# A change to a kernel

A Trainium2 kernel in raw Bass. Each change is traced through the code before it is run; then its result is given, and at the end why.

## The inputs

From the reference program:

~~~python
kernel_name = 'mk_gnn_preln_d2_gnn_r8_4f386d'
_drawn_inputs = setup_inputs
def setup_inputs(seed: int=0):
    np.random.seed(seed)
    _w = jnp.asarray
    def _rec_inputs():
        import jax
        import jax.numpy as jnp
        _gk = jax.random.key(seed)
        x = -0.0005121 + 1.001 * jax.random.normal(jax.random.fold_in(_gk, 1), (12500, 32), jnp.float32)
        src = jax.random.randint(jax.random.fold_in(_gk, 2), (400000,), 0, 12500, jnp.int32)
        dst = jax.random.randint(jax.random.fold_in(_gk, 3), (400000,), 0, 12500, jnp.int32)
        _o = jnp.argsort(dst, stable=True)
        src = src[_o]
        dst = dst[_o]
        edge_attr_32 = -9.77346e-05 + 0.999888 * jax.random.normal(jax.random.fold_in(_gk, 12), (400000, 32), jnp.float32)
        node_vec1 = jax.random.uniform(jax.random.fold_in(_gk, 13), (12500, 1), jnp.float32, 0.0, 0.999991)
        node_vec1_n2 = jax.random.uniform(jax.random.fold_in(_gk, 14), (12500, 1), jnp.float32, 0.0, 0.999991)
        return (x, src, dst, edge_attr_32, node_vec1, node_vec1_n2)
    x, src, dst, edge_attr_32, node_vec1, node_vec1_n2 = _rec_inputs()
    def _L0_gnn_setup():
        import jax, jax.numpy as jnp
        import numpy as np
        N_NODES = 12500
        N_EDGES = 200000
        D_FEAT = 32
        key = jax.random.key(seed)
        k1, k2, k3, k4, k5 = jax.random.split(key, 5)
        src_feats = jax.random.normal(k1, (N_NODES, D_FEAT), dtype=jnp.float32)
        cj = jax.random.uniform(k2, (N_NODES, 1), dtype=jnp.float32)
        ci = jax.random.uniform(k3, (N_NODES, 1), dtype=jnp.float32)
        src_idx = jax.random.randint(k4, (N_EDGES,), 0, N_NODES, dtype=jnp.int32)
        dst_idx = jax.random.randint(k5, (N_EDGES,), 0, N_NODES, dtype=jnp.int32)
        return {'src_feats': src_feats, 'cj': cj, 'ci': ci, 'src_idx': src_idx, 'dst_idx': dst_idx}
    _L0_gnn_all = _L0_gnn_setup()
    _L0_gnn_in = {k: v for k, v in _L0_gnn_all.items() if k in ()}
    del _L0_gnn_all
    def _L1_gnn_setup():
        import jax, jax.numpy as jnp
        import numpy as np
        N_NODES = 6250
        N_EDGES = 200000
        D_FEAT = 32
        key = jax.random.key(seed)
        k1, k2, k3, k4 = jax.random.split(key, 4)
        node_feat = jax.random.normal(k1, (N_NODES, D_FEAT), dtype=jnp.float32)
        edge_feat = jax.random.normal(k2, (N_EDGES, D_FEAT), dtype=jnp.float32)
        eps = jnp.zeros((1,), dtype=jnp.float32)
        src = jax.random.randint(k3, (N_EDGES,), 0, N_NODES, dtype=jnp.int64)
        dst = jax.random.randint(k4, (N_EDGES,), 0, N_NODES, dtype=jnp.int64)
        return {'node_feat': node_feat, 'edge_feat': edge_feat, 'eps': eps, 'src': src, 'dst': dst}
    _L1_gnn_all = _L1_gnn_setup()
    _L1_gnn_in = {k: v for k, v in _L1_gnn_all.items() if k in ('eps',)}
    del _L1_gnn_all
    return {'x': x, 'src': src, 'dst': dst, 'edge_attr_32': edge_attr_32, 'node_vec1': node_vec1, 'node_vec1_n2': node_vec1_n2, 'L1_gnn_eps': _L1_gnn_in['eps']}
def setup_inputs(seed=0):
    import zlib
    import numpy as np
    out = dict(_drawn_inputs(seed))
    spreads = {}
    factors = {}
    for name, (base, spread) in spreads.items():
        noise = np.random.default_rng([zlib.crc32(name.encode()), seed]).standard_normal(out[name].shape)
        drawn = base * np.exp(spread * noise) if base else spread * noise
        out[name] = jnp.asarray(drawn.astype(out[name].dtype))
    for name, factor in factors.items():
        out[name] = (out[name] * factor).astype(out[name].dtype)
    return out
~~~

## The kernel

This version passes the check below. Parts that the changes do not touch are left out, as marked.

~~~python
import concourse.bass as bass
from concourse import mybir
from contextlib import ExitStack
F32 = mybir.dt.float32
I32 = mybir.dt.int32
F16 = mybir.dt.float16
BF16 = mybir.dt.bfloat16
ALU = mybir.AluOpType
ACT = mybir.ActivationFunctionType
AX = mybir.AxisListType.X
LN_EPS = 1e-5
def gnn_two_layers(nc, x, src, dst, edge_attr, node_vec1, node_vec1_n2, eps, out):
    N, F = x.shape
# ... lines 14 to 21 stand in the diff
    assert E == NS * SUPER and NS % SLOTS == 1 and 3 < NS <= P
    WINDOW = 128
    NP = 125
    C = N // NP
    CHUNKS = 4
    CC = C // CHUNKS
    assert N == NP * C and C == CHUNKS * CC
    WINDOWS = -(-N // WINDOW)
    ACC = N + WINDOW
    LAYERS = 2
    S = 3
    J = 5
    G = C // J
    GC = CC // J
# ... lines 36 to 46 stand in the diff
    def freed(s):
        return s + 1
    src_v = src.rearrange("(r j) -> r j", j=TILES)
    attr_v = edge_attr.rearrange("(r j) f -> r (j f)", j=TILES)
    src_pv = src.rearrange("(s p j) -> p s j", p=P, j=TILES)
    dst_pv = dst.rearrange("(s p j) -> p s j", p=P, j=TILES)
    x_v = x.rearrange("(p c) f -> p c f", c=C)
    out_v = out.rearrange("(p c) f -> p c f", c=C)
    cj_v = node_vec1.rearrange("(p c) o -> p (c o)", c=C)
    ci_v = node_vec1_n2.rearrange("(p c) o -> p (c o)", c=C)
    tables = [nc.dram_tensor(f"table{l}", (N, F), F32, kind="Internal").ap() for l in range(LAYERS)]
    tables_v = [t.rearrange("(p c) f -> p c f", c=C) for t in tables]
    ctx = ExitStack()
    with ctx:
        def sb(name, shape, dt=F32):
            return ctx.enter_context(nc.sbuf_tensor(name, shape, dt))
        def pb(name, shape, dt=F32):
            return ctx.enter_context(nc.psum_tensor(name, shape, dt))
        def sem(name):
            return ctx.enter_context(nc.semaphore(name))
        ident = sb("ident", [P, P])
        ident16 = sb("ident16", [P, P], F16)
        join = sb("join", [F * S, F])
# ... lines 70 to 75 stand in the diff
        xs = sb("xs", [NP, C, F])
        centered = sb("centered", [NP, C, F])
        squares = sb("squares", [NP, CC, F])
        sums = sb("sums", [NP, C])
        mean = sb("mean", [NP, C])
        sumsq = sb("sumsq", [NP, C])
        std = sb("std", [NP, C])
        rstd = sb("rstd", [NP, C])
        cj = sb("cj", [NP, C])
# ... lines 85 to 100 stand in the diff
        any_beyond = sb("any_beyond", [P, 1])
        any_beyond_i = sb("any_beyond_i", [P, 1], I32)
        src_i = sb("src_i", [P, SLOTS, TILES], I32)
# ... lines 104 to 124 stand in the diff
            pair = candidates[0:NP, 2 * (k % 2):2 * (k % 2) + 2, :].rearrange("p b n -> p (b n)")
            return pair[:, 0:CC * F].rearrange("p (c f) -> p c f", f=F)
        def per_layer(name):
            return [sem(f"{name}{l}") for l in range(LAYERS)]
        def per_slot(name):
            return [[sem(f"{name}{l}_{k}") for k in range(SLOTS)] for l in range(LAYERS)]
        x_loaded = [sem(f"x_loaded{k}") for k in range(CHUNKS)]
        small_loaded = sem("small_loaded")
        src_pe_loaded = sem("src_pe_loaded")
        dst_loaded = sem("dst_loaded")
        pool_steps = sem("pool_steps")
        gathers_begun = sem("gathers_begun")
        consts_ready = sem("consts_ready")
        ln_eps_ready = sem("ln_eps_ready")
        dve_steps = sem("dve_steps")
        var_ready = sem("var_ready")
        std_ready = sem("std_ready")
        table_ready = sem("table_ready")
        table_stored = per_layer("table_stored")
        parts_ready = sem("parts_ready")
        src_key_ready = sem("src_key_ready")
        ends_ready = sem("ends_ready")
        ends_turned = sem("ends_turned")
        spread_ready = sem("spread_ready")
        base_spread = sem("base_spread")
        flag_ready = sem("flag_ready")
        loaded = per_slot("loaded")
# ... lines 152 to 157 stand in the diff
        rows_added = sem("rows_added")
        message1_ready = per_layer("message1_ready")
        message1_left = per_layer("message1_left")
        message2_ready = per_layer("message2_ready")
        messages_ready = per_layer("messages_ready")
        agg_ready = per_layer("agg_ready")
        acc_zeroed = sem("acc_zeroed")
        acc_added = per_layer("acc_added")
        acc_final = sem("acc_final")
        nodes_ready = sem("nodes_ready")
        nodes_used = sem("nodes_used")
        result_ready = sem("result_ready")
        out_stored = sem("out_stored")
        far_loaded = per_layer("far_loaded")
        far_gathered = per_layer("far_gathered")
        far_steps = per_layer("far_steps")
        far_added_rows = sem("far_added_rows")
        far_message1 = per_layer("far_message1")
        far_left = per_layer("far_left")
        far_message2 = per_layer("far_message2")
        far_messages = per_layer("far_messages")
        far_key_ready = per_layer("far_key_ready")
        far_onehot = per_layer("far_onehot")
        far_agg = per_layer("far_agg")
        far_added = per_layer("far_added")
        block = ctx.enter_context(nc.Block())
        def chunk(k):
            return slice(k * CC, (k + 1) * CC)
        def per_node(t, k):
            return t[:, chunk(k)].unsqueeze(2).to_broadcast([NP, CC, F])
        def edge_rows(s):
            return bass.ds(s * P, P)
        def over_supertiles(eng, step):
            step(0, 0, 0, 2)
            with eng.Fori(0, (NS - 3) // 2) as i:
                step(2 * i + 1, 1, i, 2)
                step(2 * i + 2, 0, i + 1, 2)
            step(NS - 2, 1, (NS - 3) // 2, 1)
            step(NS - 1, 0, (NS - 1) // 2, 0)
        def spread_beyond(eng):
            eng.wait_ge(flag_ready, 1)
            return eng.value_load(any_beyond_i[0:1, 0:1], min_val=0, max_val=1)
        def summed(l, slot):
            return (rows if l == 0 else attr)[:, slot, :, :].rearrange("p j f -> p (j f)")
        @block.sync
        def _(sp):
            for k in range(CHUNKS):
                sp.dma_start(xs[:, chunk(k), :], x_v[:, chunk(k), :]).then_inc(x_loaded[k], 16)
# ... lines 206 to 212 stand in the diff
                    sp.dma_start(attr[:, slot, :, :].rearrange("p j f -> p (j f)"),
                                 attr_v[edge_rows(s), :]).then_inc(landed, 16)
            for l in range(LAYERS):
                def step(s, slot, use, left):
                    sp.wait_ge(messages_ready[l], freed(s))
                    load(l, s, slot, loaded[l][slot])
                    if l == 0 and isinstance(s, int) and s == 0:
                        sp.dma_start(dst_all, dst_pv).then_inc(dst_loaded, 16)
                over_supertiles(sp, step)
                sp.wait_ge(messages_ready[l], done(NS - 1))
                with sp.If(spread_beyond(sp) > 0):
                    with sp.Fori(0, NS) as s:
                        sp.wait_ge(far_added[l], s * WINDOWS + 1)
                        load(l, s, 0, far_loaded[l])
                    sp.wait_ge(far_added[l], NS * WINDOWS + 1)
        @block.gpsimd
        def _(pool):
            pool.memset(ln_eps[:], LN_EPS).then_inc(ln_eps_ready, 1)
            pool.memset(ident[:], 0.0).then_inc(pool_steps, 1)
            pool.memset(join[:], 1.0).then_inc(pool_steps, 1)
            pool.iota(iota_sb[:], pattern=[[1, WINDOW]], base=0, channel_multiplier=0,
                      allow_small_or_imprecise_dtypes=True).then_inc(consts_ready, 1)
            pool.iota(window_start[:], pattern=[[WINDOW, WINDOWS]], base=0, channel_multiplier=0,
# ... lines 236 to 241 stand in the diff
            pool.affine_select(out=join[:], in_=join[:], compare_op=ALU.is_ge, fill=0.0, base=0,
                               pattern=[[-S, F]], channel_multiplier=1).then_inc(pool_steps, 1)
            pool.wait_ge(pool_steps, 3)
            pool.affine_select(out=join[:], in_=join[:], compare_op=ALU.is_ge, fill=0.0, base=S - 1,
                               pattern=[[S, F]], channel_multiplier=-1).then_inc(consts_ready, 1)
            def gather(l, slot, tiles, landed):
                pool.sem_inc(gathers_begun, 1)
                for j in range(tiles):
                    pool.indirect_dma_start(
                        rows[:, slot, j, :], None, tables[l],
                        bass.IndirectOffsetOnAxis(ap=src_i[:, slot, j:j + 1], axis=0),
                    ).then_inc(landed, 16)
            for l in range(LAYERS):
                if l == 1:
                    pool.wait_ge(nodes_ready, CHUNKS)
                pool.memset(acc[:], 0.0).then_inc(acc_zeroed, 1)
                def step(s, slot, use, left):
# ... lines 259 to 265 stand in the diff
                        pool.wait_ge(far_loaded[l], 16 * LOADS[l] * (s + 1))
                        gather(l, 0, TILES, far_gathered[l])
# ... lines 268 to 273 stand in the diff
                                     scale=1.0 / F).then_inc(std_ready, 1)
            def first_part(l, slot, ready):
                nc.scalar.activation(message[:, slot, :, 0], summed(l, slot),
                                     ACT.Copy if l == 0 else ACT.Relu).then_inc(ready, 1)
            def second_part(l, slot, ready):
                nc.scalar.activation(message[:, slot, :, 1], summed(l, slot), ACT.Copy).then_inc(ready, 1)
            for l in range(LAYERS):
                deviation(l, 0)
                for k in range(CHUNKS):
                    if k + 1 < CHUNKS:
# ... lines 284 to 292 stand in the diff
                    first_part(l, slot, message1_ready[l])
                    act.wait_ge(message1_left[l], s + 1)
                    second_part(l, slot, message2_ready[l])
                over_supertiles(act, step)
                with act.If(spread_beyond(act) > 0):
                    with act.Fori(0, NS) as s:
                        if l == 0:
                            act.wait_ge(far_gathered[l], 16 * TILES * (s + 1))
                        else:
                            act.wait_ge(far_added_rows, s + 1)
                        first_part(l, 0, far_message1[l])
                        act.wait_ge(far_left[l], s + 1)
                        second_part(l, 0, far_message2[l])
            for k in range(CHUNKS):
                act.wait_ge(result_ready, k + 1)
                act.dma_start(out_v[:, chunk(k), :], xs[:, chunk(k), :]).then_inc(out_stored, 16)
# ... lines 309 to 315 stand in the diff
            pe.wait_ge(spread_ready, 2)
            for k in range(2):
                nc.tensor.matmul(spread_ps[k], spread[:, k, :], ident[0:NS, 0:NS], start=True,
                                 stop=True).then_inc(base_spread, 1)
            def products(slot, out_ps, finished):
                for j in range(TILES):
                    last = nc.tensor.matmul(out_ps, message[:, slot, j * F:(j + 1) * F, :].rearrange("p f s -> p (f s)"),
                                            dst_onehot[:, slot, j, :], start=(j == 0), stop=(j == TILES - 1))
# ... lines 324 to 339 stand in the diff
                pe.wait_ge(nodes_used, 1 if l == 0 else 1 + CHUNKS)
                keys(0, 0)
                keys(1, 1)
                pe.wait_ge(parts_ready, (l + 1) * CHUNKS)
                candidate_rows(0, 0)
                def step(s, slot, use, left):
                    if left == 2:
                        keys(s + 2, slot)
                    if left >= 1:
                        pe.wait_ge(picked_ready[l], s + 1)
                        candidate_rows(s + 1, 1 - slot)
                    pe.wait_ge(messages_ready[l], done(s))
                    products(slot, agg[slot], agg_ready[l])
                over_supertiles(pe, step)
                with pe.If(spread_beyond(pe) > 0):
                    with pe.Fori(0, NS) as s:
                        with pe.Fori(0, WINDOWS) as w:
                            pe.wait_ge(far_messages[l], s + 1)
                            pe.wait_ge(far_onehot[l], s * WINDOWS + w + 1)
                            pe.wait_ge(far_added[l], s * WINDOWS + w + 1)
                            products(0, agg[0], far_agg[l])
                pe.wait_ge(acc_final, l + 1)
                for k in range(CHUNKS):
                    pe.wait_ge(nodes_used, max(1, l * CHUNKS + k))
                    for c in range(CC):
                        node = k * CC + c
                        last = nc.tensor.matmul(nodes_in(k)[:, c, :], acc[:, node:node + C * (NP - 1) + 1:C],
                                                join[:], start=True, stop=True)
                    last.then_inc(nodes_ready, 1)
        @block.vector
        def _(dve):
            steps = [0]
            def link(ins):
                steps[0] += 1
                ins.then_inc(dve_steps, 1)
                dve.wait_ge(dve_steps, steps[0])
            def center(l, k):
                link(nc.vector.reduce_sum(sums[:, chunk(k)], xs[:, chunk(k), :], AX))
                link(nc.vector.tensor_scalar(mean[:, chunk(k)], sums[:, chunk(k)], 1.0 / F, None, ALU.mult))
                link(nc.vector.tensor_tensor(centered[:, chunk(k), :], xs[:, chunk(k), :], per_node(mean, k), ALU.subtract))
                link(nc.vector.tensor_tensor(squares[:], centered[:, chunk(k), :], centered[:, chunk(k), :], ALU.mult))
                nc.vector.reduce_sum(sumsq[:, chunk(k)], squares[:], AX).then_inc(var_ready, 1)
                dve.wait_ge(var_ready, l * CHUNKS + k + 1)
            def table_rows(l, k):
                dve.wait_ge(std_ready, l * CHUNKS + k + 1)
                link(nc.vector.reciprocal(rstd[:, chunk(k)], std[:, chunk(k)]))
                if l == 0:
                    link(nc.vector.tensor_tensor(rstd[:, chunk(k)], rstd[:, chunk(k)], cj[:, chunk(k)], ALU.mult))
                nc.vector.scalar_tensor_tensor(centered[:, chunk(k), :], centered[:, chunk(k), :], 0.0,
                                               per_node(rstd, k), ALU.max, ALU.mult).then_inc(table_ready, 1)
            def table_parts(l):
                dve.wait_ge(table_ready, (l + 1) * CHUNKS)
                for k in range(CHUNKS):
                    part = [parts_v[:, k * GC:(k + 1) * GC, :, :, i] for i in range(S)]
                    whole = centered[:, chunk(k), :].rearrange("p (g j) f -> p g j f", j=J)
                    left = squares[:].rearrange("p (g j) f -> p g j f", j=J)
                    link(nc.vector.tensor_copy(part[0], whole))
                    link(nc.vector.tensor_tensor(left, whole, part[0], ALU.subtract))
                    link(nc.vector.tensor_copy(part[1], left))
                    nc.vector.tensor_tensor(part[2], left, part[1], ALU.subtract).then_inc(parts_ready, 1)
                    dve.wait_ge(parts_ready, l * CHUNKS + k + 1)
            for l in range(LAYERS):
                dve.sem_inc(messages_ready[l], SLOTS)
            dve.wait_ge(x_loaded[0], 16)
            center(0, 0)
            for k in range(CHUNKS):
                if k == 0:
                    dve.wait_ge(small_loaded, 48)
                if k + 1 < CHUNKS:
                    dve.wait_ge(x_loaded[k + 1], 16)
# ... lines 410 to 420 stand in the diff
            link(nc.vector.tensor_scalar(scaled, col_of, 1.0 / J, 0.5 / J - 0.5, ALU.mult, ALU.add))
            link(nc.vector.tensor_scalar(group_of, scaled, ROUND, ROUND, ALU.add, ALU.subtract))
            link(nc.vector.scalar_tensor_tensor(col_of, group_of, -float(J), col_of, ALU.mult, ALU.add))
# ... lines 424 to 431 stand in the diff
            nc.vector.tensor_reduce(ends[:, 1, :], dst_all, AX, ALU.max).then_inc(ends_ready, 1)
# ... lines 433 to 442 stand in the diff
            link(nc.vector.reduce_max(any_beyond[:], spread_ps[1], AX))
            nc.vector.tensor_copy(any_beyond_i[:], any_beyond[:]).then_inc(flag_ready, 1)
            dve.sem_inc(nodes_used, 1)
            link(nc.vector.tensor_scalar(base1[:], base[:], 1.0, None, ALU.add))
            link(nc.vector.tensor_tensor(key[:], dst_all, base[:].unsqueeze(2).to_broadcast([P, NS, TILES]), ALU.subtract))
# ... lines 448 to 455 stand in the diff
                def dst_onehots(slot, keys):
                    return nc.vector.tensor_tensor(
                        dst_onehot[:, slot, :, :], iota.unsqueeze(1).to_broadcast([P, TILES, WINDOW]),
                        keys.unsqueeze(2).to_broadcast([P, TILES, WINDOW]), ALU.is_equal)
                def add_rows(slot, added):
                    nc.vector.tensor_tensor(attr[:, slot, :, :], attr[:, slot, :, :], rows[:, slot, :, :],
                                            ALU.add).then_inc(added, 1)
                def after_first_part(slot, ready):
                    if l == 0:
                        nc.vector.tensor_tensor(summed(l, slot), summed(l, slot), message[:, slot, :, 0],
                                                ALU.subtract).then_inc(ready, 1)
                    else:
                        nc.vector.scalar_tensor_tensor(summed(l, slot), summed(l, slot), 0.0, message[:, slot, :, 0],
                                                       ALU.max, ALU.subtract).then_inc(ready, 1)
                def third_part(slot, ready):
                    nc.vector.tensor_tensor(message[:, slot, :, 2], summed(l, slot), message[:, slot, :, 1],
                                            ALU.subtract).then_inc(ready, 1)
                def add_window(s, slot):
                    first = dve.value_load(base_i[0:1, bass.ds(s, 1)], min_val=0, max_val=N - 1)
                    dve.wait_ge(agg_ready[l], s + 1)
                    dve.wait_ge(acc_added[l], s + 1)
                    window = acc[:, bass.ds(first, WINDOW)]
                    nc.vector.tensor_tensor(window, window, agg[slot], ALU.add).then_inc(acc_added[l], 1)
                src_onehots(0, 0)
                dve.wait_ge(acc_zeroed, l + 1)
                dve.sem_inc(acc_added[l], 1)
                def step(s, slot, use, left):
# ... lines 483 to 500 stand in the diff
                    if not (isinstance(s, int) and s == 0):
                        add_window(s - 1, 1 - slot)
                    dve.wait_ge(message2_ready[l], s + 1)
                    third_part(slot, messages_ready[l])
                over_supertiles(dve, step)
                add_window(NS - 1, 0)
                dve.wait_ge(acc_added[l], NS + 1)
                with dve.If(spread_beyond(dve) > 0):
                    dve.sem_inc(far_added[l], 1)
                    with dve.Fori(0, NS) as s:
                        if l == 0:
                            dve.wait_ge(far_gathered[l], 16 * TILES * (s + 1))
                        else:
# ... lines 514 to 522 stand in the diff
                        dve.wait_ge(far_message2[l], s + 1)
                        third_part(0, far_messages[l])
# ... lines 525 to 534 stand in the diff
                            nc.vector.tensor_tensor(window, window, agg[0], ALU.add).then_inc(far_added[l], 1)
                    dve.wait_ge(far_added[l], NS * WINDOWS + 1)
                dve.sem_inc(acc_final, 1)
                def read_nodes(k):
                    dve.wait_ge(nodes_ready, l * CHUNKS + k + 1)
                if l == 0:
                    def x1(k):
                        read_nodes(k)
                        nc.vector.tensor_tensor(squares[:], nodes_in(k), per_node(ci, k), ALU.mult).then_inc(nodes_used, 1)
                        dve.wait_ge(nodes_used, k + 2)
                        link(nc.vector.tensor_tensor(xs[:, chunk(k), :], xs[:, chunk(k), :], squares[:], ALU.add))
                        center(1, k)
                    dve.wait_ge(table_stored[0], 16 * CHUNKS)
                    x1(0)
                    for k in range(CHUNKS):
                        if k + 1 < CHUNKS:
                            x1(k + 1)
                        table_rows(1, k)
                    table_parts(1)
                    link(nc.vector.scalar_tensor_tensor(xs[:], centered[:], eps1[:, 0:1], xs[:], ALU.mult, ALU.add))
                else:
                    for k in range(CHUNKS):
                        read_nodes(k)
                        nc.vector.tensor_tensor(xs[:, chunk(k), :], xs[:, chunk(k), :], nodes_in(k),
                                                ALU.add).then_inc(nodes_used, 1)
                        dve.wait_ge(nodes_used, CHUNKS + k + 2)
                        dve.sem_inc(result_ready, 1)
_INS = ['x', 'src', 'dst', 'edge_attr_32', 'node_vec1', 'node_vec1_n2', 'L1_gnn_eps']
def kernel(**inputs):
    import numpy as np
    import concourse.bacc as bacc
    from concourse.bass_utils import run_bass_kernel_spmd
# ... lines 567 to 576 left out
~~~

## The check

Each version is built for the chip and then run in the instruction-level simulator with its race detector on. The run must end, and the outputs must be finite and agree with the reference within bounds. A version can fail by a data race, a semaphore race, a deadlock, NaN or inf, wrong values, a read of memory that it has not written, or a refusal by the build. The simulator fills memory that was never written with NaN and refuses most reads of bytes that still belong to an earlier tile.

## Change 1, to the kernel above

~~~diff
--- before.py
+++ after.py
@@ -14,8 +14,9 @@
     E = src.shape[0]
     P = 128
     TILES = 25
-    PT = 4
-    GT = TILES - PT
+    PT = [5, 4]
+    PTMAX = max(PT)
+    GT = [TILES - n for n in PT]
     SUPER = P * TILES
     NS = E // SUPER
     SLOTS = 2
@@ -36,11 +37,13 @@
     assert C == G * J and CC == GC * J
     WIDE = F * S * J
     BATCH = 4
-    BATCHES = G // BATCH
-    assert G == BATCHES * BATCH
+    ACT_BATCHES = 2
+    DVE_BATCHES = G // BATCH - ACT_BATCHES
+    DVE_GROUPS = DVE_BATCHES * BATCH
+    assert G % BATCH == 0
     MIDDLE = G // 2
     ROUND = 1.5 * 2.0 ** 23
-    GATHERED = 16 * GT
+    GATHERED = [16 * n for n in GT]
     LOADS = [1, 2]
     def done(s):
         return s + SLOTS + 1
@@ -70,6 +73,8 @@
         iota_sb = sb("iota_sb", [P, WINDOW])
         window_start = sb("window_start", [P, WINDOWS])
         group_key = sb("group_key", [NP, G])
+        less_group_key = sb("less_group_key", [NP, G])
+        one = sb("one", [P, 1])
         ln_eps = sb("ln_eps", [P, 1])
         eps_in = sb("eps_in", [NP, 1])
         eps1 = sb("eps1", [NP, 1])
@@ -85,16 +90,10 @@
         ci = sb("ci", [NP, C])
         parts = sb("parts", [NP, G * WIDE], BF16)
         parts_v = parts[:].rearrange("p (g f s j) -> p g j f s", f=F, s=S, j=J)
-        src_pe = sb("src_pe", [P, NS, PT], I32)
-        src_key = sb("src_key", [P, NS * PT], F16)
-        member = sb("member", [P, NS * PT, J], BF16)
+        src_key = sb("src_key", [P, NS * PTMAX], F16)
+        member = sb("member", [P, NS * PTMAX, J], BF16)
         key = sb("key", [P, NS, TILES])
         dst_all = key[:].bitcast(I32)
-        ends = sb("ends", [P, 2, NS])
-        ends_of = sb("ends_of", [NS, 2])
-        span = sb("span", [NS, 1])
-        beyond = sb("beyond", [NS, 1])
-        spread = sb("spread", [NS, 2, P])
         base = sb("base", [P, NS])
         base1 = sb("base1", [P, NS])
         base_i = sb("base_i", [P, NS], I32)
@@ -104,21 +103,29 @@
         rows = sb("rows", [P, SLOTS, TILES, F])
         attr = sb("attr", [P, SLOTS, TILES, F])
         message = sb("message", [P, SLOTS, TILES * F, S], BF16)
-        src_onehot = sb("src_onehot", [NP, SLOTS, G, PT * P], BF16)
-        picked = sb("picked", [P, PT, F, S * J])
+        src_onehot = [sb(f"src_onehot{k}", [NP, G, PT[k] * P], BF16) for k in range(SLOTS)]
+        key_copy = sb("key_copy", [NP, PTMAX * P], F16)
+        picked = sb("picked", [P, PTMAX * WIDE], BF16)
         dst_onehot = sb("dst_onehot", [P, SLOTS, TILES, WINDOW], BF16)
         room = dst_onehot[:].rearrange("p a b c -> p (a b c)").bitcast(F32)
-        row_of, col_of, group_of, scaled = (room[:, k * NS * PT:(k + 1) * NS * PT] for k in range(4))
+        EDGES = NS * PTMAX
+        row_of, col_of, group_of, scaled = (room[:, k * EDGES:(k + 1) * EDGES] for k in range(4))
+        room = attr[:].rearrange("p a b c -> p (a b c)")
+        src_pe = room[:, 0:EDGES].bitcast(I32).rearrange("p (s t) -> p s t", t=PTMAX)
+        room = room[:, EDGES:]
+        ends = room[:, 0:2 * NS].rearrange("p (k s) -> p k s", k=2)
+        spread = room[0:NS, 2 * NS:2 * NS + 2 * P].rearrange("p (k c) -> p k c", k=2)
+        ends_of, span, beyond = (room[0:NS, 2 * NS + 2 * P + k:2 * NS + 2 * P + k + n] for k, n in ((0, 2), (2, 1), (3, 1)))
         acc = sb("acc", [F * S, ACC])
-        far = sb("far", [P, TILES])
-        far_dst = sb("far_dst", [P, TILES])
-        far_key = sb("far_key", [P, TILES])
+        room = picked[:].bitcast(F32)
+        far, far_dst, far_key = (room[:, k * TILES:(k + 1) * TILES] for k in range(3))
         BANK = 512
-        candidates = pb("candidates", [P, PT, BANK])
+        candidates = pb("candidates", [P, PTMAX, BANK])
         agg_ps = pb("agg_ps", [P, BANK])
         agg = [agg_ps[0:F * S, k * WINDOW:(k + 1) * WINDOW] for k in range(SLOTS)]
-        iota = pb("iota", [P, BANK])[:, 0:WINDOW]
-        key_rows = [pb(f"key_rows{k}", [P, 2 * BANK], F16)[0:NP, 0:PT * P] for k in range(SLOTS)]
+        key_banks = [pb(f"key_rows{k}", [P, 2 * BANK], F16) for k in range(SLOTS)]
+        key_rows = [key_banks[k][0:NP, 0:PT[k] * P] for k in range(SLOTS)]
+        iota = key_banks[1][:, 2 * (BANK - WINDOW):].bitcast(F32)
         low_ps, high_ps = candidates[0:NS, 0, 0:P], candidates[0:NS, 1, 0:P]
         spread_ps = [candidates[:, 2 + k, 0:NS] for k in range(2)]
         def nodes_in(k):
@@ -152,6 +159,9 @@
         gathered = per_slot("gathered")
         key_rows_ready = per_layer("key_rows_ready")
         src_onehot_ready = per_layer("src_onehot_ready")
+        act_onehot_ready = per_layer("act_onehot_ready")
+        key_copied = per_layer("key_copied")
+        distance_ready = per_layer("distance_ready")
         candidates_ready = per_layer("candidates_ready")
         picked_ready = per_layer("picked_ready")
         rows_ready = per_layer("rows_ready")
@@ -206,7 +216,7 @@
             sp.dma_start(cj[:], cj_v).then_inc(small_loaded, 16)
             sp.dma_start(ci[:], ci_v).then_inc(small_loaded, 16)
             sp.dma_start(eps_in[:], eps.partition_broadcast(NP)).then_inc(small_loaded, 16)
-            sp.dma_start(src_pe[:], src_pv[:, :, GT:TILES]).then_inc(src_pe_loaded, 16)
+            sp.dma_start(src_pe, src_pv[:, :, TILES - PTMAX:TILES]).then_inc(src_pe_loaded, 16)
             def load(l, s, slot, landed):
                 sp.dma_start(src_i[:, slot, :], src_v[edge_rows(s), :]).then_inc(landed, 16)
                 if l == 1:
@@ -236,6 +246,9 @@
                       allow_small_or_imprecise_dtypes=True).then_inc(consts_ready, 1)
             pool.iota(group_key[:], pattern=[[P, G]], base=-MIDDLE * P, channel_multiplier=1,
                       allow_small_or_imprecise_dtypes=True).then_inc(consts_ready, 1)
+            pool.iota(less_group_key[:], pattern=[[-P, G]], base=MIDDLE * P, channel_multiplier=-1,
+                      allow_small_or_imprecise_dtypes=True).then_inc(consts_ready, 1)
+            pool.memset(one[:], 1.0).then_inc(consts_ready, 1)
             pool.wait_ge(pool_steps, 2)
             pool.affine_select(out=ident[:], in_=ident[:], compare_op=ALU.not_equal, fill=1.0, base=0,
                                pattern=[[-1, P]], channel_multiplier=1).then_inc(consts_ready, 1)
@@ -259,7 +272,7 @@
                     pool.wait_ge(loaded[l][slot], 16 * LOADS[l] * (use + 1))
                     pool.wait_ge(messages_ready[l], freed(s))
                     pool.wait_ge(table_stored[l], 16 * CHUNKS)
-                    gather(l, slot, GT, gathered[l][slot])
+                    gather(l, slot, GT[slot], gathered[l][slot])
                 over_supertiles(pool, step)
                 with pool.If(spread_beyond(pool) > 0):
                     with pool.Fori(0, NS) as s:
@@ -268,6 +281,7 @@
         @block.scalar
         def _(act):
             act.wait_ge(ln_eps_ready, 1)
+            act.wait_ge(consts_ready, 7)
             def deviation(l, k):
                 act.wait_ge(var_ready, l * CHUNKS + k + 1)
                 nc.scalar.activation(std[:, chunk(k)], sumsq[:, chunk(k)], ACT.Sqrt, bias=ln_eps[0:NP, 0:1],
@@ -284,9 +298,27 @@
                         deviation(l, k + 1)
                     act.wait_ge(table_ready, l * CHUNKS + k + 1)
                     act.dma_start(tables_v[l][:, chunk(k), :], centered[:, chunk(k), :]).then_inc(table_stored[l], 16)
+                def src_onehots(s, slot):
+                    act.wait_ge(key_copied[l], s + 1)
+                    for b in range(ACT_BATCHES):
+                        groups = range(DVE_GROUPS + b * BATCH, DVE_GROUPS + (b + 1) * BATCH)
+                        for g in groups:
+                            last = nc.scalar.activation(src_onehot[slot][:, g, :], key_copy[:, 0:PT[slot] * P], ACT.Abs,
+                                                        bias=less_group_key[:, g:g + 1])
+                        last.then_inc(distance_ready[l], 1)
+                        act.wait_ge(distance_ready[l], s * ACT_BATCHES + b + 1)
+                        for g in groups:
+                            last = nc.scalar.activation(src_onehot[slot][:, g, :], src_onehot[slot][:, g, :], ACT.Relu,
+                                                        bias=one[0:NP, 0:1], scale=-1.0)
+                        last.then_inc(act_onehot_ready[l], 1)
+                src_onehots(0, 0)
                 def step(s, slot, use, left):
+                    if left >= 1:
+                        if not (isinstance(s, int) and s == 0):
+                            act.wait_ge(candidates_ready[l], s)
+                        src_onehots(s + 1, 1 - slot)
                     if l == 0:
-                        act.wait_ge(gathered[l][slot], GATHERED * (use + 1))
+                        act.wait_ge(gathered[l][slot], GATHERED[slot] * (use + 1))
                         act.wait_ge(rows_ready[l], s + 1)
                     else:
                         act.wait_ge(rows_added, s + 1)
@@ -309,7 +341,7 @@
             act.wait_ge(out_stored, 16 * CHUNKS)
         @block.tensor
         def _(pe):
-            pe.wait_ge(consts_ready, 5)
+            pe.wait_ge(consts_ready, 7)
             pe.wait_ge(ends_ready, 2)
             for k, turned in enumerate((low_ps, high_ps)):
                 nc.tensor.transpose(turned, ends[:, k, :], ident[:]).then_inc(ends_turned, 1)
@@ -324,16 +356,18 @@
                 last.then_inc(finished, 1)
             for l in range(LAYERS):
                 def keys(s, slot):
-                    for t in range(PT):
-                        column = src_key[:, bass.ds(s * PT + t, 1)].to_broadcast([P, NP])
+                    for t in range(PT[slot]):
+                        column = src_key[:, bass.ds(s * PTMAX + PTMAX - PT[slot] + t, 1)].to_broadcast([P, NP])
                         last = nc.tensor.transpose(key_rows[slot][:, t * P:(t + 1) * P], column, ident16[:])
                     last.then_inc(key_rows_ready[l], 1)
                 def candidate_rows(s, slot):
                     for g in range(G):
-                        if g % BATCH == 0:
-                            pe.wait_ge(src_onehot_ready[l], s * BATCHES + g // BATCH + 1)
-                        for t in range(PT):
-                            last = nc.tensor.matmul(candidates[:, t, 0:WIDE], src_onehot[:, slot, g, t * P:(t + 1) * P],
+                        if g % BATCH == 0 and g < DVE_GROUPS:
+                            pe.wait_ge(src_onehot_ready[l], s * DVE_BATCHES + g // BATCH + 1)
+                        elif g % BATCH == 0:
+                            pe.wait_ge(act_onehot_ready[l], s * ACT_BATCHES + g // BATCH - DVE_BATCHES + 1)
+                        for t in range(PT[slot]):
+                            last = nc.tensor.matmul(candidates[:, t, 0:WIDE], src_onehot[slot][:, g, t * P:(t + 1) * P],
                                                     parts[:, g * WIDE:(g + 1) * WIDE], start=(g == 0), stop=(g == G - 1))
                     last.then_inc(candidates_ready[l], 1)
                 pe.wait_ge(src_key_ready, 2)
@@ -410,11 +444,11 @@
                     center(0, k + 1)
                 table_rows(0, k)
             link(nc.vector.tensor_scalar(eps1[:], eps_in[:], 1.0, None, ALU.add))
-            dve.wait_ge(consts_ready, 5)
+            dve.wait_ge(consts_ready, 7)
             nc.vector.tensor_copy(ident16[:], ident[:]).then_inc(src_key_ready, 1)
             link(nc.vector.tensor_copy(iota, iota_sb[:]))
             dve.wait_ge(src_pe_loaded, 16)
-            src_flat = src_pe[:].rearrange("p s t -> p (s t)")
+            src_flat = src_pe.rearrange("p s t -> p (s t)")
             link(nc.vector.tensor_scalar(scaled, src_flat, 1.0 / C, 0.5 / C - 0.5, ALU.mult, ALU.add))
             link(nc.vector.tensor_scalar(row_of, scaled, ROUND, ROUND, ALU.add, ALU.subtract))
             link(nc.vector.scalar_tensor_tensor(col_of, row_of, -float(C), src_flat, ALU.mult, ALU.add))
@@ -424,8 +458,8 @@
             link(nc.vector.tensor_scalar(group_of, group_of, float(P), -float(MIDDLE * P), ALU.mult, ALU.add))
             nc.vector.tensor_tensor(src_key[:], group_of, row_of, ALU.add).then_inc(src_key_ready, 1)
             link(nc.vector.tensor_tensor(
-                member[:], iota_sb[:, 0:J].unsqueeze(1).to_broadcast([P, NS * PT, J]),
-                col_of.unsqueeze(2).to_broadcast([P, NS * PT, J]), ALU.is_equal))
+                member[:], iota_sb[:, 0:J].unsqueeze(1).to_broadcast([P, EDGES, J]),
+                col_of.unsqueeze(2).to_broadcast([P, EDGES, J]), ALU.is_equal))
             table_parts(0)
             dve.wait_ge(dst_loaded, 16)
             nc.vector.tensor_reduce(ends[:, 0, :], dst_all, AX, ALU.min).then_inc(ends_ready, 1)
@@ -433,10 +467,10 @@
             dve.wait_ge(ends_turned, 2)
             link(nc.vector.tensor_reduce(ends_of[:, 0:1], low_ps, AX, ALU.min))
             link(nc.vector.tensor_reduce(ends_of[:, 1:2], high_ps, AX, ALU.max))
-            link(nc.vector.tensor_tensor(span[:], ends_of[:, 1:2], ends_of[:, 0:1], ALU.subtract))
-            link(nc.vector.tensor_scalar(beyond[:], span[:], float(WINDOW), None, ALU.is_ge))
+            link(nc.vector.tensor_tensor(span, ends_of[:, 1:2], ends_of[:, 0:1], ALU.subtract))
+            link(nc.vector.tensor_scalar(beyond, span, float(WINDOW), None, ALU.is_ge))
             nc.vector.tensor_copy(spread[:, 0, :], ends_of[:, 0:1].to_broadcast([NS, P])).then_inc(spread_ready, 1)
-            nc.vector.tensor_copy(spread[:, 1, :], beyond[:].to_broadcast([NS, P])).then_inc(spread_ready, 1)
+            nc.vector.tensor_copy(spread[:, 1, :], beyond.to_broadcast([NS, P])).then_inc(spread_ready, 1)
             dve.wait_ge(base_spread, 2)
             link(nc.vector.tensor_copy(base[:], spread_ps[0]))
             link(nc.vector.tensor_copy(base_i[:], spread_ps[0]))
@@ -448,8 +482,11 @@
             for l in range(LAYERS):
                 def src_onehots(s, slot):
                     dve.wait_ge(key_rows_ready[l], s + 1)
-                    for g in range(G):
-                        one = nc.vector.tensor_scalar(src_onehot[:, slot, g, :], key_rows[slot], group_key[:, g:g + 1],
+                    if not (isinstance(s, int) and s == 0):
+                        dve.wait_ge(distance_ready[l], s * ACT_BATCHES)
+                    nc.vector.tensor_copy(key_copy[:, 0:PT[slot] * P], key_rows[slot]).then_inc(key_copied[l], 1)
+                    for g in range(DVE_GROUPS):
+                        one = nc.vector.tensor_scalar(src_onehot[slot][:, g, :], key_rows[slot], group_key[:, g:g + 1],
                                                       None, ALU.is_equal)
                         if g % BATCH == BATCH - 1:
                             one.then_inc(src_onehot_ready[l], 1)
@@ -483,18 +520,21 @@
                     if left >= 1:
                         src_onehots(s + 1, 1 - slot)
                     dve.wait_ge(candidates_ready[l], s + 1)
+                    n = PT[slot]
                     nc.vector.tensor_tensor(
-                        picked[:].rearrange("p t f k -> p t (f k)").rearrange("p t (q j) -> p t q j", j=J),
-                        candidates[:, :, 0:WIDE].rearrange("p t (q j) -> p t q j", j=J),
-                        member[:, bass.ds(s * PT, PT), :].unsqueeze(2).to_broadcast([P, PT, F * S, J]),
+                        picked[:, 0:n * WIDE].rearrange("p (t q j) -> p t q j", t=n, j=J),
+                        candidates[:, 0:n, 0:WIDE].rearrange("p t (q j) -> p t q j", j=J),
+                        member[:, bass.ds(s * PTMAX + PTMAX - n, n), :].unsqueeze(2).to_broadcast([P, n, F * S, J]),
                         ALU.mult).then_inc(picked_ready[l], 1)
                     dve.wait_ge(picked_ready[l], s + 1)
-                    nc.vector.reduce_sum(rows[:, slot, GT:TILES, :], picked[:], AX).then_inc(rows_ready[l], 1)
+                    nc.vector.reduce_sum(rows[:, slot, GT[slot]:TILES, :], picked[:, 0:n * WIDE].rearrange("p (t f k) -> p t f k", t=n, f=F), AX).then_inc(rows_ready[l], 1)
                     if l == 1:
                         dve.wait_ge(rows_ready[l], s + 1)
-                        dve.wait_ge(gathered[l][slot], GATHERED * (use + 1))
+                        dve.wait_ge(gathered[l][slot], GATHERED[slot] * (use + 1))
                         dve.wait_ge(loaded[l][slot], 16 * LOADS[l] * (use + 1))
                         add_rows(slot, rows_added)
+                    if slot == 1 and left == 2:
+                        dve.wait_ge(key_rows_ready[l], s + 3)
                     dst_onehots(slot, key[:, bass.ds(s, 1), :].rearrange("p o j -> p (o j)"))
                     dve.wait_ge(message1_ready[l], s + 1)
                     after_first_part(slot, message1_left[l])
@@ -514,9 +554,9 @@
                             dve.wait_ge(far_gathered[l], 16 * TILES * (s + 1))
                             add_rows(0, far_added_rows)
                         keys = key[:, bass.ds(s, 1), :].rearrange("p o j -> p (o j)")
-                        nc.vector.tensor_scalar(far[:], keys, float(WINDOW), None, ALU.is_ge).then_inc(far_steps[l], 1)
+                        nc.vector.tensor_scalar(far, keys, float(WINDOW), None, ALU.is_ge).then_inc(far_steps[l], 1)
                         dve.wait_ge(far_steps[l], 2 * s + 1)
-                        nc.vector.scalar_tensor_tensor(far_dst[:], keys, base1[:, bass.ds(s, 1)], far[:], ALU.add,
+                        nc.vector.scalar_tensor_tensor(far_dst, keys, base1[:, bass.ds(s, 1)], far, ALU.add,
                                                        ALU.mult).then_inc(far_steps[l], 1)
                         dve.wait_ge(far_message1[l], s + 1)
                         after_first_part(0, far_left[l])
@@ -525,10 +565,10 @@
                         with dve.Fori(0, WINDOWS) as w:
                             nth = s * WINDOWS + w + 1
                             dve.wait_ge(far_steps[l], 2 * s + 2)
-                            nc.vector.tensor_scalar(far_key[:], far_dst[:], window_start[:, bass.ds(w, 1)], 1.0,
+                            nc.vector.tensor_scalar(far_key, far_dst, window_start[:, bass.ds(w, 1)], 1.0,
                                                     ALU.subtract, ALU.subtract).then_inc(far_key_ready[l], 1)
                             dve.wait_ge(far_key_ready[l], nth)
-                            dst_onehots(0, far_key[:]).then_inc(far_onehot[l], 1)
+                            dst_onehots(0, far_key).then_inc(far_onehot[l], 1)
                             dve.wait_ge(far_agg[l], nth)
                             dve.wait_ge(far_added[l], nth)
                             window = acc[:, bass.ds(w * WINDOW, WINDOW)]
~~~

### Trace

1. Hunks in order.
 - PT becomes [5, 4], so GT is [20, 21] and PTMAX is 5.
 - G = 20 groups split into DVE_GROUPS = 12 (3 batches) and 8 for ACT (2 batches). GATHERED is per slot.
 - New buffers: `less_group_key`, `one`, `key_copy`. `src_onehot` is two tensors. `picked` becomes BF16.
 - `src_pe`, `ends`, `spread`, `ends_of`, `span` and `beyond` move into `attr`. `far*` move into `picked`.
 - `candidates` takes 5 banks, and `iota` moves into the bank of `key_rows[1]`.
 - New semaphores: act_onehot_ready, key_copied, distance_ready. consts_ready is now awaited at 7.
 - ACT gains `src_onehots`. PE waits split by batch. DVE copies keys, picks n tiles, and gains a wait for key_rows_ready at s + 3.

2. PSUM space. candidates 5, agg 1, key banks 2: 8 banks exactly. key_rows[0] holds 640 F16 = 1280 B. key_rows[1] holds 512 F16 = 1024 B. iota starts at F16 element 2*(512-128) = 768, byte 1536, and runs to 2048. The bytes are disjoint.

3. SBUF space, in bytes per partition, each tensor rounded up to 32.
 - Constants: 512+256+128+512+416+96+96+32*4 = 2144.
 - xs and centered 25600, squares 3200, seven [NP, C] tensors 2912, parts 19200: running 53056.
 - src_key 1280, member 6272, key 12512, three base tensors 1536, flags 64, src_i 224: 74944.
 - rows 6400, attr 6400, message 9600: 97344.
 - src_onehot 25600+20480: 143424. key_copy 1280, picked 4800, dst_onehot 12800: 162304.
 - acc 12628*4 = 50512, rounded to 50528: 212832.

 The Trainium skill's SBUF page gives 224 minus 16 KiB, which is 212992. That leaves almost nothing. It fits, narrowly; the previous version sums to 212224 the same way.

4. Aliases in `attr` (1600 words). src_pe takes 625, ends 250, spread 256, then 4 more: 1135. Who overwrites them? Layer 0 never loads attr (`if l == 1`). The layer 1 load follows `sp.wait_ge(messages_ready[l], done(NS - 1))` of layer 0, behind every setup read. The early sem_inc of messages_ready[1] cannot let SP skip that. dst_onehot's room holds 4*625 = 2500 of 3200 words.

5. consts_ready: iota_sb, window_start, group_key, less_group_key, one, ident and join give 7. The waits for 7 are on the total. The DVE local named `one` lives inside its own `src_onehots`, so ACT's `one[0:NP, 0:1]` still names the tensor.

6. Does ACT's one-hot give the right values? group_key = 128g - 1280 + p, and less_group_key = 1280 - 128g - p, its negative. Keys run from -1280 to 1276, exact in F16. Abs gives integers up to about 2556; BF16 rounding leaves 0 and 1 exact and larger ones at least 1. Relu(1 - d) is then 1 only for d = 0. The in-place Relu follows `act.wait_ge(distance_ready[l], s * ACT_BATCHES + b + 1)`. For s=0: 1, 2; s=1: 3, 4; s=124: 249, 250. These match the increments.

7. PE waits for one-hots. g=0,4,8: 3s+1, 3s+2, 3s+3. g=12: 2s + 3 - 3 + 1 = 2s+1. g=16: 2s+2. All agree with the producers.

8. Could ACT overwrite src_onehot[1-slot] while PE reads it? In step s it writes s+1, whose slot was last read by candidate_rows(s-1), the s-th increment; `act.wait_ge(candidates_ready[l], s)` covers that. Step 0 in layer 1: ACT first waits key_copied[1] >= 1, which DVE raises after having seen candidates_ready[0] reach 125. Ordered.

9. key_copy reuse. DVE writes key s after distance_ready >= 2s, so both Abs batches of s-1 are complete. For s=0 in layer 1, DVE is behind candidates_ready[0] = 125, which is behind ACT's last Relu. Relu does not read key_copy.

10. Shared bank of iota and key_rows[1]: can PE write while DVE reads? The PSUM page makes any overlap by bank and quadrant an error, disjoint bytes included.
 - Start: keys(1,1) waits nodes_used >= 1, after the linked copy into iota. DVE step 0 waits key_rows_ready >= 2 in src_onehots(1,1) before reading iota.
 - Step 1 (slot 1): PE writes keys(3,1) after products(0), which waited messages_ready >= 3, raised by third_part(0), behind dst_onehots(0) on DVE. DVE's dst_onehots(1) waits for key_rows_ready >= 4, that is keys 0..3 complete.
 - Step 2 (slot 0): PE writes keys(4,0) in the other bank. The next bank-1 write, keys(5,1), follows products(2), after third_part(2).
 - Step 123: left is 1, PE issues no keys, and the last bank-1 write, keys(123,1), was at step 121. Step 124: none.
 - Layer 1: keys wait nodes_used >= 5, after all iota reads of layer 0.

 Transposes clear bits, not data, so iota's DVE-written values survive; nothing accumulates there.

11. DVE reads of key_rows: src_onehots(s+1, 1-slot) in step s touches the opposite bank from PE's keys(s+2, slot). The next writer of that bank comes after third_part(s). No overlap.

12. Does the new wait close a cycle? DVE at step 1 waits on keys(3,1). PE needs picked_ready 1, one-hots of 1 (DVE step 0 and ACT step 0), and messages_ready 3. ACT's step 0 one-hots need only key_copied 2 before its message part. All were issued before DVE's wait. A middle trip, s=61: PE needs products(60), hence third_part(60), already done. ACT step s needs candidates_ready s and key_copied s+2; DVE raises the latter after distance_ready 2(s+1), made by ACT in step s-1. No cycle.

13. Picking. Slot 0: n=5, member 5s..5s+4, picked 2400 elements. Slot 1: n=4, member 5s+1..5s+4, matching the key column 5s+1+t and rows 21..24. Is BF16 `picked` lossy? Each candidate is one BF16 part selected by a one-hot, so times 0 or 1 it is exact. The reduce takes (f, s, j) with k = 15 into F32 rows. One PSUM operand, one SBUF operand: legal. Slot 1 never reads bank 4.

14. Gathers: 20 tiles in slot 0, 21 in slot 1; waits 320(use+1) and 336(use+1) agree. Together with the picked tiles, all 25 are written.

15. The far path aliases `picked` in 75 of 1200 words, and DVE alone touches these; they begin after `dve.wait_ge(acc_added[l], NS + 1)`, whose last increment comes behind the last reduce. A supertile spans about 100 nodes, below 128, so that branch should not run anyway.

16. Weighing: no fault found. The riskiest access is DVE's iota read beside PE's key transposes in one bank, closed by `dve.wait_ge(key_rows_ready[l], s + 3)` with products(s-1)'s wait on messages_ready. The remaining risk is the narrow margin in SBUF. The forecast is a pass.

Verdict before the run: it passes the check (chance of passing: 86 in 100).

### Result

The version passed the check.

## Why change 1 passed

A near version failed with a data race:

~~~text
PsumBankConflict: PSUM bank conflict (core 0): DVE READ(key_rows0) and the earlier Activation READ(key_rows0) both use PSUM bank 6, partitions 0-31, and nothing orders them: the earlier instruction is Activation instruction #20 and engine DVE is only synchronized with Activation instructions through #6.
Prior Instruction I-1172 : ACT Activation out=[dt.bfloat16@src_onehot0_set+12160:[[12800, 125], [1, 640]]] in=[dt.float16@key_rows0_set:[[1024, 125], [1, 640]], dt.float32@less_group_key_set+19:[[20, 125], [1, 1]], 1, 0] func=ActivationFunctionType.Abs  update:S[distance_ready0]++1
[cut]
~~~

From that version to this one (the hunks that bear on the fault; 5 others are left out):

~~~diff
--- before.py
+++ after.py
@@ -108,5 +105,6 @@
         message = sb("message", [P, SLOTS, TILES * F, S], BF16)
         src_onehot = [sb(f"src_onehot{k}", [NP, G, PT[k] * P], BF16) for k in range(SLOTS)]
-        picked = sb("picked", [P, PTMAX, F, S * J], BF16)
+        key_copy = sb("key_copy", [NP, PTMAX * P], F16)
+        picked = sb("picked", [P, PTMAX * WIDE], BF16)
         dst_onehot = sb("dst_onehot", [P, SLOTS, TILES, WINDOW], BF16)
         room = dst_onehot[:].rearrange("p a b c -> p (a b c)").bitcast(F32)
@@ -115,16 +113,18 @@
         room = attr[:].rearrange("p a b c -> p (a b c)")
         src_pe = room[:, 0:EDGES].bitcast(I32).rearrange("p (s t) -> p s t", t=PTMAX)
-        ends = room[:, EDGES:EDGES + 2 * NS].rearrange("p (k s) -> p k s", k=2)
-        spread = room[0:NS, EDGES + 2 * NS:EDGES + 2 * NS + 2 * P].rearrange("p (k c) -> p k c", k=2)
+        room = room[:, EDGES:]
+        ends = room[:, 0:2 * NS].rearrange("p (k s) -> p k s", k=2)
+        spread = room[0:NS, 2 * NS:2 * NS + 2 * P].rearrange("p (k c) -> p k c", k=2)
+        ends_of, span, beyond = (room[0:NS, 2 * NS + 2 * P + k:2 * NS + 2 * P + k + n] for k, n in ((0, 2), (2, 1), (3, 1)))
         acc = sb("acc", [F * S, ACC])
-        far = sb("far", [P, TILES])
-        far_dst = sb("far_dst", [P, TILES])
-        far_key = sb("far_key", [P, TILES])
+        room = picked[:].bitcast(F32)
+        far, far_dst, far_key = (room[:, k * TILES:(k + 1) * TILES] for k in range(3))
         BANK = 512
         candidates = pb("candidates", [P, PTMAX, BANK])
         agg_ps = pb("agg_ps", [P, BANK])
         agg = [agg_ps[0:F * S, k * WINDOW:(k + 1) * WINDOW] for k in range(SLOTS)]
-        iota = agg_ps[:, SLOTS * WINDOW:(SLOTS + 1) * WINDOW]
-        key_rows = [pb(f"key_rows{k}", [P, 2 * BANK], F16)[0:NP, 0:PT[k] * P] for k in range(SLOTS)]
+        key_banks = [pb(f"key_rows{k}", [P, 2 * BANK], F16) for k in range(SLOTS)]
+        key_rows = [key_banks[k][0:NP, 0:PT[k] * P] for k in range(SLOTS)]
+        iota = key_banks[1][:, 2 * (BANK - WINDOW):].bitcast(F32)
         low_ps, high_ps = candidates[0:NS, 0, 0:P], candidates[0:NS, 1, 0:P]
         spread_ps = [candidates[:, 2 + k, 0:NS] for k in range(2)]
@@ -161,4 +161,5 @@
         src_onehot_ready = per_layer("src_onehot_ready")
         act_onehot_ready = per_layer("act_onehot_ready")
+        key_copied = per_layer("key_copied")
         distance_ready = per_layer("distance_ready")
         candidates_ready = per_layer("candidates_ready")
@@ -299,9 +300,9 @@
                     act.dma_start(tables_v[l][:, chunk(k), :], centered[:, chunk(k), :]).then_inc(table_stored[l], 16)
                 def src_onehots(s, slot):
-                    act.wait_ge(key_rows_ready[l], s + 1)
+                    act.wait_ge(key_copied[l], s + 1)
                     for b in range(ACT_BATCHES):
                         groups = range(DVE_GROUPS + b * BATCH, DVE_GROUPS + (b + 1) * BATCH)
                         for g in groups:
-                            last = nc.scalar.activation(src_onehot[slot][:, g, :], key_rows[slot], ACT.Abs,
+                            last = nc.scalar.activation(src_onehot[slot][:, g, :], key_copy[:, 0:PT[slot] * P], ACT.Abs,
                                                         bias=less_group_key[:, g:g + 1])
                         last.then_inc(distance_ready[l], 1)
@@ -482,4 +483,7 @@
                 def src_onehots(s, slot):
                     dve.wait_ge(key_rows_ready[l], s + 1)
+                    if not (isinstance(s, int) and s == 0):
+                        dve.wait_ge(distance_ready[l], s * ACT_BATCHES)
+                    nc.vector.tensor_copy(key_copy[:, 0:PT[slot] * P], key_rows[slot]).then_inc(key_copied[l], 1)
                     for g in range(DVE_GROUPS):
                         one = nc.vector.tensor_scalar(src_onehot[slot][:, g, :], key_rows[slot], group_key[:, g:g + 1],
@@ -530,4 +534,6 @@
                         dve.wait_ge(loaded[l][slot], 16 * LOADS[l] * (use + 1))
                         add_rows(slot, rows_added)
+                    if slot == 1 and left == 2:
+                        dve.wait_ge(key_rows_ready[l], s + 3)
                     dst_onehots(slot, key[:, bass.ds(s, 1), :].rearrange("p o j -> p (o j)"))
                     dve.wait_ge(message1_ready[l], s + 1)
~~~

The place most easily broken is the one-hot work now split between ACT and DVE from one set of transposed keys. In the near version ACT's `src_onehots` waited on `key_rows_ready` and ran `ACT.Abs` on `key_rows[slot]`, while DVE compared the same `key_rows[slot]`. The message names that pair: a DVE read and an Activation read of key_rows0, both in bank 6, nothing ordering them. The PSUM page states the rule: two engines on one bank and quadrant collide, reads against reads included.

Here DVE alone reads the PSUM keys. It copies them to SBUF with `nc.vector.tensor_copy(key_copy[:, 0:PT[slot] * P], key_rows[slot])`, and ACT reads `key_copy` after `act.wait_ge(key_copied[l], s + 1)`. The single buffer is safe to rewrite because DVE first waits `distance_ready[l]` at `s * ACT_BATCHES`, 2s, so both Abs batches of every earlier supertile are finished.

The near version also kept `iota` in the bank of `agg`, where PE's `products` could write during DVE's `dst_onehots`; that is a likely second conflict, not run. Now `iota` shares the bank of `key_rows[1]`, and `dve.wait_ge(key_rows_ready[l], s + 3)` puts `keys(s + 2, 1)` before DVE's read, while the next transposes into that bank wait behind later `products`.

On a chip. No chip run of this version is shown, and a pass in the simulator leaves that open.

The trace in hindsight. The forecast was right. Steps 9 and 10 decided it: step 9 orders the reuse of `key_copy` (2s before key s is written), and step 10 orders the `iota` reads against the transposes. The gap is that steps 10 and 11 treat the key banks only as PE against DVE. The trace never says that ACT must stay out of them, which is the pair in the message. Recounted sums agree: 212832 B of about 208 KiB, the earlier 212224 B, 1135 words in `attr`. Step 3's rounding to 32 B is an assumption about the allocator; the build settles only that the kernel fits. Step 5's count of seven can be read off in full: the `window_start` increment is the first context line of its hunk in the diff. The run settles for the simulator the doubts about deadlock and BF16 `picked`.

To carry over. When work on one PSUM tile is split between ScalarE and VectorE, check that their reads of that bank and quadrant are ordered, or that one engine reads an SBUF copy whose reuse is guarded; two reads alone already collide.
